# A change to a kernel

A Trainium2 kernel in raw Bass. Each change is traced through the code before it is run; then its result is given, and at the end why.

## The inputs

From the reference program:

~~~python
kernel_name = 'mk_lm_tower_d1_tok_ids512_r4_483175'
~~~

The reference program's inputs, by name, type and shape:

~~~text
x: int32 [2, 1024]
L0_tok_emb_table: float32 [125, 128]
L0_tok_conv_w: float32 [128, 4, 2]
L0_attn_Wq: float32 [512, 128]
L0_attn_Wk: float32 [512, 128]
L0_attn_Wv: float32 [512, 128]
L0_attn_Wo: float32 [128, 512]
L0_ffn_ln_g: float32 [128]
L0_ffn_ln_b: float32 [128]
L0_ffn_attn_w: float32 [128, 128]
L0_ffn_attn_b: float32 [128]
L0_ffn_gate_w: float32 [8, 128]
L0_ffn_fc1_w: float32 [8, 512, 128]
L0_ffn_fc1_b: float32 [8, 512]
L0_ffn_fc2_w: float32 [8, 128, 512]
L0_ffn_fc2_b: float32 [8, 128]
L0_ffn_next_w: float32 [128, 128]
L0_ffn_next_b: float32 [128]
~~~

## The kernel

This version passes the check below. Parts that the changes do not touch are left out, as marked.

~~~python
from contextlib import ExitStack
import concourse.bass as bass
from concourse import mybir
F32 = mybir.dt.float32
F32R = mybir.dt.float32r
BF16 = mybir.dt.bfloat16
I32 = mybir.dt.int32
ALU = mybir.AluOpType
ACT = mybir.ActivationFunctionType
AX = mybir.AxisListType
C = 128
B, S = 2, 1024
HEADS, D = 8, 64
PAIRS = HEADS // 2
STEPS = B * PAIRS
CHUNK = 128
NCH = B * S // CHUNK
KCH = S // CHUNK
GROUP = 4
NG = NCH // GROUP
E, HID = 8, 512
HC = HID // 128
TAPS = 2
EPS = 1e-5
SCALE = float(D) ** -0.5
BANK = 512
SLOTS = 3
QUARTERS = 4
POOL_ADDS = 6
def prologue_order():
    return [("q",), ("k",)] + [("max", h, qc) for h in range(2) for qc in range(KCH)] + [("rows",)]
def step_order(prepare):
    maxes = [("max", h, qc) for h in range(2) for qc in range(KCH)]
    between = {0: [("q",), ("k",)]}
    at = 0
    for kc, n in zip(range(1, KCH), (1, 3, 3, 3, 2, 2, 2)):
        between[kc] = maxes[at:at + n]
        at += n
    order = []
    for kc in range(KCH):
        extra = between[kc] if prepare else []
        order += [("exp", kc, 0)] + extra[:1] + [("exp", kc, 1)] + extra[1:]
        if kc:
            order.append(("pv", kc - 1))
    if prepare:
        order.append(("rows",))
    return order + [("pv", KCH - 1), ("den",)]
PROLOGUE = prologue_order()
ITEMS = len([i for i in step_order(True) if i[0] != "pv"])
assert ITEMS % SLOTS == 0
def numbered(prologue, prepare=True):
    n = 0
    for item in (PROLOGUE if prologue else step_order(prepare)):
        if item[0] == "pv":
            yield item, None
        else:
            yield item, n
            n += 1
def item_count(s, n):
    return n + 1 if s is None else s * ITEMS + (len(PROLOGUE) + n + 1)
def slot_of(s_prologue, n):
    return (n if s_prologue else len(PROLOGUE) + n) % SLOTS
def adds_before_reuse(kc):
    return kc - 1 if kc < 2 else max(kc - 2, 1)
def build(nc, x, emb, conv_w, wq, wk, wv, wo, ln_g, ln_b, attn_w, attn_b,
          fc1_w, fc1_b, fc2_w, fc2_b, next_w, next_b, out):
    VOCAB = emb.shape[0]
    with ExitStack() as ctx:
        def sem(name):
            return ctx.enter_context(nc.semaphore(name))
        def sb(name, shape, dt=F32, scope=ctx):
            return scope.enter_context(nc.sbuf_tensor(name, shape, dt))
        slots = [ctx.enter_context(nc.psum_tensor(f"slot{i}", [128, 2 * BANK], F32)) for i in range(SLOTS)]
        acc_o = ctx.enter_context(nc.psum_tensor("acc_o", [128, 2 * BANK], F32))
        def bank(k):
            t = slots[k // 2] if k < 2 * SLOTS else acc_o
            return t[:, (k % 2) * BANK:(k % 2 + 1) * BANK]
        ident = sb("ident", [128, 128])
        ones64 = sb("ones64", [128, D])
        iota_i = sb("iota_i", [128, 1], I32)
        iota_f = sb("iota_f", [128, 1])
        eps = sb("eps", [128, 1])
        group_mask = sb("group_mask", [128, 32])
        chunk_mask = sb("chunk_mask", [KCH, KCH, CHUNK], BF16)
        woT = sb("woT", [128, PAIRS, C])
# ... lines 86 to 90 left out
        rstd = sb("rstd", [128, GROUP])
        residual = sb("residual", [128, NCH, C])
        attn_out = sb("attn_out", [128, STEPS, S])
        v_all = sb("v_all", [128, STEPS, KCH, 2 * D])
        with ExitStack() as front:
            emb_sb = sb("emb_sb", [VOCAB, C], F32, front)
            conv_sb = sb("conv_sb", [C, 4, TAPS], F32, front)
# ... lines 98 to 101 left out
            wvR = sb("wvR", [C, HEADS * D], F32R, front)
            wvL = sb("wvL", [C, HEADS * D], F32R, front)
            raw_small = sb("raw_small", [128, 2, C], F32, front)
            raw_bias = sb("raw_bias", [43, C], F32, front)
        with ExitStack() as att:
            sums = [sb(f"sums{h}", [128, S], F32, att) for h in range(2)]
            den_sb = sb("den_sb", [128, S], F32, att)
            o_sb = sb("o_sb", [128, S], F32, att)
            wqk = sb("wqk", [C, PAIRS, 2, 2 * D], F32, att)
            xR = sb("xR", [C, B * S], F32R, att)
            xL = sb("xL", [C, B * S], F32R, att)
            w_stR = sb("w_stR", [C, 2, 2 * D], F32R, att)
            w_stL = sb("w_stL", [C, 2, 2 * D], F32R, att)
            q_full = [[sb(f"q_full{p}{h}", [128, S], F32R, att) for h in range(2)] for p in range(2)]
            q_max = [[sb(f"q_max{p}{h}", [128, S], F32R, att) for h in range(2)] for p in range(2)]
            k_round = [[sb(f"k_round{p}{h}", [128, S], F32R, att) for h in range(2)] for p in range(2)]
            k_rest = [[sb(f"k_rest{p}{h}", [128, S], F32R, att) for h in range(2)] for p in range(2)]
            v_st = [sb(f"v_st{p}", [128, KCH, 2 * D], F32, att) for p in range(2)]
            probs = [[sb(f"probs{h}{i}", [128, S], F32, att) for i in range(2)] for h in range(2)]
            maxes = [sb(f"maxes{h}", [128, KCH], F32, att) for h in range(2)]
        fc1T = sb("fc1T", [128, E, HC, C])
        fc2T = sb("fc2T", [128, E, HC, C])
# ... lines 124 to 135 left out
        PAD = 2 * NCH * C
# ... lines 137 to 141 left out
        FCN = E * HC * C
# ... lines 143 to 156 left out
        xt_filled, x_rounded, x_rest = sem("xt_filled"), sem("x_rounded"), sem("x_rest")
        v_filled, v_even_sb, v_odd_sb = sem("v_filled"), sem("v_even_sb"), sem("v_odd_sb")
        ln_stats, ln_aggr, ln_std, ln_rstd, ln_out = (sem(n) for n in ("ln_stats", "ln_aggr", "ln_std", "ln_rstd", "ln_out"))
        pads_made = sem("pads_made")
        filled = sem("filled")
        pv_done = sem("pv_done")
        exped = sem("exped")
        rounded = sem("rounded")
        split = sem("split")
        maxed = sem("maxed")
        rows_made = sem("rows_made")
        summed = [sem("summed_a"), sem("summed_b")]
        den_copied = sem("den_copied")
        o_copied = sem("o_copied")
        inverted = sem("inverted")
        normalised = sem("normalised")
        w_staged = sem("w_staged")
        v_staged = sem("v_staged")
        wo_filled, h1_made, nt_filled, normT_made = sem("wo_filled"), sem("h1_made"), sem("nt_filled"), sem("normT_made")
        xa_filled, xa_made = sem("xa_filled"), sem("xa_made")
        fct_filled, fct_even_sb, fct_odd_sb = sem("fct_filled"), sem("fct_even_sb"), sem("fct_odd_sb")
        hid_filled, hid_made, y_filled, y_made = sem("hid_filled"), sem("hid_made"), sem("y_filled"), sem("y_made")
        z_filled, z_biased, z_made, out_made = sem("z_filled"), sem("z_biased"), sem("z_made"), sem("out_made")
        def release(item, s, v):
            kind = item[0]
            if kind == "exp":
                return exped, s * 2 * KCH + (2 * item[1] + item[2] + 1)
            if kind in "qk":
                return split, v * 4 + (2 if kind == "q" else 4)
            if kind == "max":
                return maxed, v * 2 * KCH + (KCH * item[1] + item[2] + 1)
            if kind == "rows":
                return rows_made, v * 2 + 2
            return den_copied, s + 1
        out_d = out.rearrange("b (e p) c -> e p b c", p=CHUNK)
        block = ctx.enter_context(nc.Block())
        @block.sync
        def _(sp):
            for b in range(B):
                sp.dma_start(ids[:, b * S:(b + 1) * S], x[b:b + 1, :].partition_broadcast(VOCAB)
                             .rearrange("p a n -> p (a n)")).then_inc(ids_loaded, 16)
            sp.dma_start(raw_w[:, 2], wv.rearrange("(r p) c -> p r c", p=128)).then_inc(w_loaded, 16)
            sp.dma_start(raw_wo, wo.rearrange("c (r e) -> c r e", e=128)).then_inc(w_loaded, 16)
            sp.dma_start(raw_small[:, 0, :], attn_w).then_inc(small_loaded, 16)
            sp.dma_start(raw_small[:, 1, :], next_w).then_inc(small_loaded, 16)
            sp.dma_start(raw_bias[0:32, :], fc1_b.rearrange("e (r p) -> (e r) p", p=128)).then_inc(small_loaded, 16)
            sp.dma_start(raw_bias[32:40, :], fc2_b).then_inc(small_loaded, 16)
            for i, vec in enumerate((ln_g, ln_b, attn_b)):
                sp.dma_start(raw_bias[40 + i:41 + i, :], vec.rearrange("(a c) -> a c", a=1)).then_inc(small_loaded, 16)
            sp.dma_start(next_b_row[:, :], next_b.rearrange("(a c) -> a c", a=1).partition_broadcast(128)
                         .rearrange("p a c -> p (a c)")).then_inc(small_loaded, 16)
            sp.wait_ge(v_staged, STEPS)
            for e in range(0, E, 2):
                sp.dma_start(raw_fc1[:, e:e + 2], fc1_w[e:e + 2].rearrange("e (r p) c -> p e r c", p=128)).then_inc(fc_loaded, 16)
                sp.dma_start(raw_fc2[:, e:e + 2], fc2_w[e:e + 2].rearrange("e d (r c) -> d e r c", c=C)).then_inc(fc_loaded, 16)
            for e in range(E):
                sp.wait_ge(out_made, e + 1)
                sp.dma_start(out_d[e], out_sb[e % 2][:, :, :]).then_inc(out_stored[e % 2], 16)
            for stored in out_stored:
                sp.wait_ge(stored, 16 * E // 2)
        @block.tensor
        def _(pe):
# ... lines 219 to 233 left out
            pe.wait_ge(tables_sb, 2)
            pe.matmul(bank(7)[0:VOCAB, 0:TAPS * C], embT[:, :], convT[:, :], start=True, stop=True).then_inc(folded_ready, 1)
            pe.wait_ge(small_loaded, 16 * 8)
            for i in range(2):
# ... lines 238 to 254 left out
            for g in range(NG):
# ... lines 256 to 268 left out
                for j in range(GROUP):
                    t = g * GROUP + j
                    if t >= 4:
                        pe.wait_ge((v_even_sb, v_odd_sb)[t % 2], (t - 4) // 2 + 1)
                    rows = slice(t * CHUNK, (t + 1) * CHUNK)
                    for i, (xs, ws) in enumerate(((xR, wvR), (xL, wvR), (xR, wvL))):
                        last = pe.matmul(bank(4 + t % 4), xs[:, rows], ws[:, :], start=(i == 0), stop=(i == 2))
                    last.then_inc(v_filled, 1)
            def prep_item(item, slot, p, v, token0):
                kind = item[0]
                if kind in "qk":
                    if kind == "q":
                        pe.wait_ge(w_staged, v * 2 + 2)
                    w = "qk".index(kind)
                    for half in range(2):
                        cols = bass.ds(token0 + half * BANK, BANK)
                        for i, (ws, xs) in enumerate(((w_stR, xR), (w_stL, xR), (w_stR, xL))):
                            last = pe.matmul(slot[:, half * BANK:(half + 1) * BANK], ws[:, w, :], xs[:, cols],
                                             start=(i == 0), stop=(i == 2))
                elif kind == "max":
                    _, h, qc = item
                    if h == 0 and qc == 0:
                        pe.wait_ge(split, v * 4 + 4)
                    for half in range(2):
                        cols = slice(half * BANK, (half + 1) * BANK)
                        last = pe.matmul(slot[:, cols], q_full[p][h][:, qc * CHUNK:(qc + 1) * CHUNK],
                                         k_round[p][h][:, cols], start=True, stop=True)
                else:
                    pe.wait_ge(maxed, v * 2 * KCH + 2 * KCH)
                    for h in range(2):
                        last = pe.transpose(slot[0:KCH, h * BANK:h * BANK + CHUNK], maxes[h][:, :], ident[:, :])
                last.then_inc(filled, 1)
            def pe_step(s, p, prepare, s_is_first=False):
                v = s + 1
                token0 = (v // PAIRS) * S if prepare else 0
                plan = list(numbered(False, prepare))
                if s_is_first:
                    earlier = [(i, n, None, 0) for i, n in numbered(True)]
# ... lines 307 to 309 left out
                for item, n in plan:
                    if n is None:
                        kc = item[1]
                        pe.wait_ge(exped, s * 2 * KCH + (2 * kc + 2))
                        if kc == 0:
                            pe.wait_ge(v_staged, s + 1)
                            if not s_is_first:
                                pe.wait_ge(o_copied, s)
                        for half in range(2):
                            cols = slice(half * BANK, (half + 1) * BANK)
                            for h in range(2):
                                last = pe.matmul(acc_o[h * D:(h + 1) * D, cols], v_st[p][:, kc, h * D:(h + 1) * D],
                                                 probs[h][kc % 2][:, cols], start=(kc == 0), stop=(kc == KCH - 1))
                        last.then_inc(pv_done, 1)
                        continue
                    slot = slots[slot_of(False, n)]
                    pe.wait_ge(*emptied[n])
                    emptied.append(release(item, s, v))
                    if item[0] == "exp":
                        _, kc, h = item
                        if kc == 0:
                            pe.wait_ge(rows_made, s * 2 + (h + 1))
                        keys = slice(kc * CHUNK, (kc + 1) * CHUNK)
                        for i, (ks, qs) in enumerate(((k_round, q_full), (k_rest, q_max))):
                            for half in range(2):
                                cols = slice(half * BANK, (half + 1) * BANK)
                                last = pe.matmul(slot[:, cols], ks[p][h][:, keys], qs[p][h][:, cols],
                                                 start=(i == 0), stop=(i == 1))
                        last.then_inc(filled, 1)
                    elif item[0] == "den":
                        for h in range(2):
                            pe.wait_ge(summed[h], (s + 1) * (KCH - 1))
                        for half in range(2):
                            cols = slice(half * BANK, (half + 1) * BANK)
                            for h in range(2):
                                last = pe.matmul(slot[h * D:(h + 1) * D, cols], ones64[:, :], sums[h][:, cols],
                                                 start=True, stop=True)
                        last.then_inc(filled, 1)
                    else:
                        prep_item(item, slot, 1 - p, v, token0)
            pe.wait_ge(v_even_sb, NCH // 2)
            pe.wait_ge(v_odd_sb, NCH // 2)
            pe.wait_ge(pads_made, 1)
            emptied = []
            for item, n in numbered(True):
                if n >= SLOTS:
                    pe.wait_ge(*emptied[n - SLOTS])
                emptied.append(release(item, 0, 0))
                prep_item(item, slots[slot_of(True, n)], 0, 0, 0)
            pe_step(0, 0, True, s_is_first=True)
            with pe.Fori(1, STEPS - 2, 2) as it:
                pe_step(it, 1, True)
                pe_step(it + 1, 0, True)
            pe_step(STEPS - 1, 1, False)
            def fct(k):
                if k >= 4:
                    pe.wait_ge((fct_even_sb, fct_odd_sb)[k % 2], (k - 4) // 2 + 1)
                pe.wait_ge(fc_loaded, 16 * 2 * E // 2)
                raw = raw_fc1 if k % 2 == 0 else raw_fc2
                for r in range(HC):
                    last = pe.transpose(bank(k % 4)[:, r * C:(r + 1) * C], raw[:, k // 2, r, :], ident[:, :])
                last.then_inc(fct_filled, 1)
            pe.wait_ge(o_copied, STEPS)
            pe.wait_ge(den_copied, STEPS)
            for g in range(NG):
                if g < NG // B:
                    pe.wait_ge(normalised, PAIRS)
                else:
                    if g == NG // B:
                        for k in range(4):
                            fct(k)
                    pe.wait_ge(normalised, STEPS)
                for j in range(GROUP):
                    b, kc = divmod(g * GROUP + j, KCH)
# ... lines 384 to 403 left out
            def hidden(e):
                if e == 0:
                    pe.wait_ge(fct_even_sb, E)
                    pe.wait_ge(fct_odd_sb, E)
                    pe.wait_ge(xa_made, NG)
                if e >= SLOTS:
                    pe.wait_ge(hid_made, HC * (e - SLOTS + 1))
                toks = xaT[:, :].rearrange("c (b n) -> c b n", b=B)[:, :, e * CHUNK:(e + 1) * CHUNK]
                slot = slots[e % SLOTS][:, :].rearrange("p (r b n) -> p r b n", r=HC, b=B)
                for r in range(HC):
                    last = pe.matmul(slot[:, r], fc1T[:, e, r, :], toks, start=True, stop=True)
                last.then_inc(hid_filled, 1)
            def second(e):
                pe.wait_ge(hid_made, HC * (e + 1))
                if e >= 2:
                    pe.wait_ge(z_biased, e - 1)
                for r in range(HC):
                    last = pe.matmul(acc_o[:, (e % 2) * BANK:(e % 2) * BANK + B * CHUNK], fc2T[:, e, r, :],
                                     hidT[e % 2][:, r, :], start=(r == 0), stop=(r == HC - 1))
                last.then_inc(y_filled, 1)
            def third(e):
                pe.wait_ge(y_made, e + 1)
                for b in range(B):
                    o = (e % 2) * BANK + B * CHUNK + b * C
                    last = pe.matmul(acc_o[:, o:o + C], yT[e % 2][:, b * CHUNK:(b + 1) * CHUNK], next_wT,
                                     start=True, stop=True)
                last.then_inc(z_filled, 1)
# ... lines 431 to 438 left out
        def _(act):
# ... lines 440 to 443 left out
            for w in range(2):
                act.wait_ge(turned, 2 + w)
                src = bank(1 + w).rearrange("c (r n) -> c r n", n=128)
                act.copy(wqk[:, :, w, :], src).then_inc(weights_sb, 1)
            act.wait_ge(turned, 4)
            act.copy(wvR[:, :], bank(3)).then_inc(weights_sb, 2)
            act.wait_ge(turned, 5)
            act.copy(woT[:, :, :], bank(4).rearrange("p (r c) -> p r c", c=C)).then_inc(weights_sb, 2)
            def ln_sqrt(n):
                act.wait_ge(ln_aggr, GROUP * (n + 1))
                act.activation(std[:, :], mv[:, :, 1], ACT.Sqrt, bias=eps[:, 0:1]).then_inc(ln_std, 1)
            def relu(g):
                act.wait_ge(conv_filled, g + 1)
                act.activation(h0[:, g * GROUP:(g + 1) * GROUP, :],
                               bank(g % 2).rearrange("p (t c) -> p t c", c=C), ACT.Relu).then_inc(h0_made, 1)
# ... lines 459 to 461 left out
            for g in range(NG):
                ln_sqrt(g)
                act.wait_ge(xt_filled, g + 1)
                act.copy(xR[:, g * BANK:(g + 1) * BANK], bank(2 + g % 2)).then_inc(x_rounded, 1)
                if g + 2 < NG:
                    relu(g + 2)
                for j in range(0, GROUP, 2):
                    b, kc = divmod(g * GROUP + j, KCH)
                    act.wait_ge(v_filled, g * GROUP + j + 1)
                    act.copy(v_all[:, b * PAIRS:(b + 1) * PAIRS, kc, :],
                             bank(4 + j).rearrange("p (r d) -> p r d", r=PAIRS)).then_inc(v_even_sb, 1)
            def act_item(item, n, count, slot, p, s, first):
                kind = item[0]
                if kind == "exp":
                    _, kc, h = item
                    act.wait_ge(filled, count)
                    if not (first and kc < 2):
                        act.wait_ge(pv_done, s * KCH + (kc - 1))
                        act.wait_ge(summed[h], s * (KCH - 1) + adds_before_reuse(kc))
                    act.activation(probs[h][kc % 2][:, :], slot[:, :], ACT.Exp, scale=SCALE).then_inc(exped, 1)
                elif kind in "qk":
                    act.wait_ge(filled, count)
                    for h in range(2):
                        part = slot[h * D:(h + 1) * D, :]
                        tops = (q_full[p][h][0:D, :], q_max[p][h][0:D, :]) if kind == "q" else \
                            (k_round[p][h][0:D, :], k_round[p][h][D:128, :])
                        for top in tops:
                            act.copy(top, part).then_inc(rounded, 1)
                elif kind == "den":
                    act.wait_ge(pv_done, s * KCH + KCH)
                    if not first:
                        act.wait_ge(normalised, s)
                    act.copy(o_sb[:, :], acc_o[:, :]).then_inc(o_copied, 1)
                    act.wait_ge(filled, count)
                    act.copy(den_sb[:, :], slot[:, :]).then_inc(den_copied, 1)
            def act_step(s, p, prepare, first=False):
                for item, n in numbered(False, prepare):
                    if n is not None:
                        act_item(item, n, item_count(s, n), slots[slot_of(False, n)],
                                 p if item[0] == "exp" else 1 - p, s, first)
            act.wait_ge(pads_made, 1)
            for item, n in numbered(True):
                act_item(item, n, item_count(None, n), slots[slot_of(True, n)], 0, 0, True)
            act_step(0, 0, True, first=True)
            with act.Fori(1, STEPS - 2, 2) as it:
                act_step(it, 1, True)
                act_step(it + 1, 0, True)
            act_step(STEPS - 1, 1, False)
            def fct_copy(k):
                act.wait_ge(fct_filled, k + 1)
                act.copy(fc1T[:, k // 2, :, :], bank(k % 4).rearrange("p (r c) -> p r c", c=C)).then_inc(fct_even_sb, 1)
            def norm_t(g):
                act.wait_ge(nt_filled, g + 1)
                if g >= 2:
                    act.wait_ge(xa_filled, g - 1)
                act.activation(normT[g % 2][:, :], bank(4 + g), ACT.Identity, bias=b_col, scale=g_col).then_inc(normT_made, 1)
            def xa_copy(g):
                act.wait_ge(xa_filled, g + 1)
                act.activation(xaT[:, g * BANK:(g + 1) * BANK], bank(4 + g), ACT.Identity, bias=attn_b_col).then_inc(xa_made, 1)
            act.wait_ge(o_copied, STEPS)
            for what, i in (("ln", 0), ("fct", 0), ("fct", 2), ("ln", 1), ("fct", 4), ("fct", 6), ("nt", 0),
                            ("ln", 2), ("fct", 8), ("xa", 0), ("nt", 1), ("fct", 10),
# ... lines 524 to 548 left out
        def _(dve):
# ... lines 550 to 553 left out
            for t in range(TAPS):
                dve.tensor_tensor(conv_diag[:, t, :].rearrange("o (g i) -> o g i", i=4),
                                  conv_sb[:, :, t].unsqueeze(1).broadcast_to([C, 32, 4]),
                                  group_mask[:, :].unsqueeze(2).broadcast_to([C, 32, 4]), ALU.mult).then_inc(diag_made, 1)
            dve.wait_ge(iota_cast, 1)
            dve.wait_ge(ids_loaded, 16 * B)
# ... lines 560 to 567 left out
            dve.wait_ge(weights_sb, 4)
            dve.tensor_tensor(wvL[:, :], bank(3), wvR[:, :].bitcast(F32), ALU.subtract).then_inc(wv_rest, 1)
            dve.wait_ge(turned, 6)
            dve.tensor_copy(small[:, :], bank(5)[:, 0:2 * C + 43]).then_inc(small_sb, 1)
            def layernorm(n, src, dst):
# ... lines 573 to 579 left out
                dve.wait_ge(ln_std, n + 1)
                dve.reciprocal(rstd[:, :], std[:, :]).then_inc(ln_rstd, 1)
                dve.wait_ge(ln_rstd, n + 1)
                for j in range(GROUP):
                    dve.tensor_scalar(dst[:, j, :], src[:, j, :], mv[:, j, 0:1], rstd[:, j:j + 1],
                                      ALU.subtract, ALU.mult).then_inc(ln_out, 1)
            for g in range(NG):
                own = slice(g * GROUP, (g + 1) * GROUP)
# ... lines 588 to 590 left out
                dve.tensor_tensor(xL[:, g * BANK:(g + 1) * BANK], bank(2 + g % 2),
                                  xR[:, g * BANK:(g + 1) * BANK].bitcast(F32), ALU.subtract).then_inc(x_rest, 1)
                for j in range(1, GROUP, 2):
                    b, kc = divmod(g * GROUP + j, KCH)
                    dve.wait_ge(v_filled, g * GROUP + j + 1)
                    dve.tensor_copy(v_all[:, b * PAIRS:(b + 1) * PAIRS, kc, :],
                                    bank(4 + j).rearrange("p (r d) -> p r d", r=PAIRS)).then_inc(v_odd_sb, 1)
            def stage_w(v):
                src = wqk[:, v % PAIRS, :, :]
                dve.tensor_copy(w_stR[:, :, :], src).then_inc(w_staged, 1)
                dve.wait_ge(w_staged, v * 2 + 1)
                dve.tensor_tensor(w_stL[:, :, :], src, w_stR[:, :, :].bitcast(F32), ALU.subtract).then_inc(w_staged, 1)
            def dve_item(item, count, slot, p, s, v, first):
                kind = item[0]
                if kind == "exp":
                    _, kc, h = item
                    if h == 1 and kc >= POOL_ADDS:
                        dve.wait_ge(exped, s * 2 * KCH + (2 * kc + 1))
                        dve.wait_ge(summed[0], s * (KCH - 1) + (kc - 1))
                        dve.tensor_tensor(sums[0][:, :], sums[0][:, :], probs[0][kc % 2][:, :], ALU.add).then_inc(summed[0], 1)
                elif kind in "qk":
                    for h in range(2):
                        part = slot[h * D:(h + 1) * D, :]
                        if kind == "q":
                            dve.wait_ge(rounded, v * 8 + (2 * h + 2))
                            dve.tensor_tensor(q_full[p][h][D:128, :], part, q_full[p][h][0:D, :].bitcast(F32),
                                              ALU.subtract).then_inc(split, 1)
                        else:
                            dve.wait_ge(rounded, v * 8 + (2 * h + 6))
                            dve.tensor_tensor(k_rest[p][h][0:D, :], part, k_round[p][h][0:D, :].bitcast(F32),
                                              ALU.subtract).then_inc(split, 1)
                elif kind == "max":
                    _, h, qc = item
                    dve.wait_ge(filled, count)
                    dve.reduce_max(maxes[h][:, qc:qc + 1], slot[:, :], AX.X).then_inc(maxed, 1)
                elif kind == "rows":
                    dve.wait_ge(filled, count)
                    for h in range(2):
                        dve.tensor_tensor(q_max[p][h][D:D + KCH, :].rearrange("c (a n) -> c a n", a=KCH),
                                          slot[0:KCH, h * BANK:h * BANK + CHUNK].unsqueeze(1)
                                          .broadcast_to([KCH, KCH, CHUNK]),
                                          chunk_mask[:, :, :], ALU.mult).then_inc(rows_made, 1)
            def invert(s, i):
                dve.wait_ge(den_copied, s + 1)
                cols = slice(i * S // QUARTERS, (i + 1) * S // QUARTERS)
                dve.reciprocal(den_sb[:, cols], den_sb[:, cols]).then_inc(inverted, 1)
            def dve_step(s, p, prepare, first=False):
                quarters = list(range(0 if first else QUARTERS))
                for item, n in numbered(False, prepare):
                    if quarters and item[0] == "exp" and item[2] == 1:
                        invert(s - 1, quarters.pop(0))
                    if n is not None:
                        dve_item(item, item_count(s, n), slots[slot_of(False, n)], 1 - p, s, s + 1, first)
                    if item == ("max", 0, 2):
                        stage_w(s + 2)
            dve.wait_ge(pads_made, 1)
            stage_w(0)
            for item, n in numbered(True):
                dve_item(item, item_count(None, n), slots[slot_of(True, n)], 0, 0, 0, True)
                if item == ("max", 0, 2):
                    stage_w(1)
            dve_step(0, 0, True, first=True)
            with dve.Fori(1, STEPS - 2, 2) as it:
                dve_step(it, 1, True)
                dve_step(it + 1, 0, True)
            dve_step(STEPS - 1, 1, False)
            for i in range(QUARTERS):
                invert(STEPS - 1, i)
            def fct_copy(k):
                dve.wait_ge(fct_filled, k + 1)
                dve.tensor_copy(fc2T[:, k // 2, :, :], bank(k % 4).rearrange("p (r c) -> p r c", c=C)).then_inc(fct_odd_sb, 1)
            for g in range(NG):
                own = slice(g * GROUP, (g + 1) * GROUP)
                dve.wait_ge(wo_filled, g + 1)
                dve.wait_ge(residual_made, NG)
                dve.tensor_tensor(residual[:, own, :], bank(4 + g).rearrange("p (t c) -> p t c", c=C),
                                  residual[:, own, :], ALU.add).then_inc(h1_made, 1)
# ... lines 668 to 672 left out
            for e in range(E + 1):
# ... lines 674 to 677 left out
                if e >= 1:
# ... lines 679 to 682 left out
                    dve.tensor_tensor(z_pre[i][:, :, :],
                                      acc_o[:, i * BANK + B * CHUNK:(i + 1) * BANK].rearrange("p (b c) -> p b c", b=B),
                                      next_b_row[:, :].unsqueeze(1).broadcast_to([128, B, C]), ALU.add).then_inc(z_biased, 1)
        @block.gpsimd
        def _(pool):
            pool.memset(ident[:, :], 0.0).then_inc(zeroed, 1)
            pool.memset(chunk_mask[:, :, :], 0.0).then_inc(zeroed, 1)
            pool.memset(group_mask[:, :], 1.0).then_inc(zeroed, 1)
            pool.memset(ones64[:, :], 1.0)
            pool.memset(eps[:, :], EPS)
            pool.iota(iota_i[:, :], pattern=[[0, 1]], base=0, channel_multiplier=1)
            pool.wait_ge(zeroed, 3)
            pool.affine_select(out=group_mask[:, :], in_=group_mask[:, :], compare_op=ALU.is_ge, fill=0.0, base=0,
                               pattern=[[-4, 32]], channel_multiplier=1).then_inc(zeroed, 1)
            pool.wait_ge(zeroed, 4)
# ... lines 698 to 702 left out
                               pattern=[[-1, KCH], [0, CHUNK]], channel_multiplier=1)
            for p in range(2):
                for h in range(2):
                    pool.memset(q_max[p][h][:, :].bitcast(F32), 0.0)
                    last = pool.memset(k_rest[p][h][:, :].bitcast(F32), 1.0)
            last.then_inc(pads_made, 1)
            def stage_v(v, p):
                pool.tensor_copy(v_st[p][:, :, :], v_all[:, v, :, :]).then_inc(v_staged, 1)
            for g in range(NG):
                own = slice(g * GROUP, (g + 1) * GROUP)
                pool.wait_ge(ln_out, GROUP * (g + 1))
                pool.wait_ge(onehot_made, B + 1)
                pool.tensor_tensor(residual[:, own, :], h0[:, own, :], x1[:, own, :], ALU.add).then_inc(residual_made, 1)
            pool.wait_ge(v_even_sb, NCH // 2)
            pool.wait_ge(v_odd_sb, NCH // 2)
            stage_v(0, 0)
            def normalise(s):
                pool.wait_ge(inverted, s * QUARTERS + QUARTERS)
                pool.tensor_tensor(attn_out[:, s, :], o_sb[:, :], den_sb[:, :], ALU.mult).then_inc(normalised, 1)
            def pool_step(s, p, prepare, first=False):
                for kc in range(1, KCH):
                    if kc == 6 and not first:
                        normalise(s - 1)
                    for h in range(2):
                        if h == 0 and kc >= POOL_ADDS:
                            continue
                        pool.wait_ge(exped, s * 2 * KCH + (2 * kc + h + 1))
                        if kc == 1 and not first:
                            pool.wait_ge(den_copied, s)
                        if kc > 1:
                            pool.wait_ge(summed[h], s * (KCH - 1) + (kc - 1))
                        before = probs[h][0] if kc == 1 else sums[h]
                        pool.tensor_tensor(sums[h][:, :], before[:, :], probs[h][kc % 2][:, :], ALU.add).then_inc(summed[h], 1)
                    if prepare and kc == 1:
                        if not first:
                            pool.wait_ge(pv_done, s * KCH)
                        stage_v(s + 1, 1 - p)
            pool_step(0, 0, True, first=True)
            with pool.Fori(1, STEPS - 2, 2) as it:
                pool_step(it, 1, True)
                pool_step(it + 1, 0, True)
            pool_step(STEPS - 1, 1, False)
            normalise(STEPS - 1)
            h1 = residual[:, :, :].rearrange("p (b e) c -> p b e c", b=B)
            for e in range(E):
# ... lines 748 to 751 left out
_INS = ["x", "L0_tok_emb_table", "L0_tok_conv_w", "L0_attn_Wq", "L0_attn_Wk", "L0_attn_Wv", "L0_attn_Wo",
        "L0_ffn_ln_g", "L0_ffn_ln_b", "L0_ffn_attn_w", "L0_ffn_attn_b", "L0_ffn_fc1_w", "L0_ffn_fc1_b",
        "L0_ffn_fc2_w", "L0_ffn_fc2_b", "L0_ffn_next_w", "L0_ffn_next_b"]
_OUT = ((2, 1024, 128), "float32")
def kernel(**inputs):
# ... lines 757 to 761 left out
    for name in _INS:
        a = np.ascontiguousarray(inputs[name])
        arrays[f"in_{name}"] = a
        args.append(nc.dram_tensor(f"in_{name}", a.shape, mybir.dt.from_np(a.dtype), kind="ExternalInput").ap())
    args.append(nc.dram_tensor("out_h", _OUT[0], mybir.dt.from_np(np.dtype(_OUT[1])), kind="ExternalOutput").ap())
# ... lines 767 to 770 left out
~~~

## The check

Each version is built for the chip and then run in the instruction-level simulator with its race detector on. The run must end, and the outputs must be finite and agree with the reference within bounds. A version can fail by a data race, a semaphore race, a deadlock, NaN or inf, wrong values, a read of memory that it has not written, or a refusal by the build. The simulator fills memory that was never written with NaN and refuses most reads of bytes that still belong to an earlier tile.

## Change 1, to the kernel above

~~~diff
--- before.py
+++ after.py
@@ -25,8 +25,7 @@
 SCALE = float(D) ** -0.5
 BANK = 512
 SLOTS = 3
-QUARTERS = 4
-POOL_ADDS = 6
+POOL_ADDS = 4
 def prologue_order():
     return [("q",), ("k",)] + [("max", h, qc) for h in range(2) for qc in range(KCH)] + [("rows",)]
 def step_order(prepare):
@@ -76,7 +75,7 @@
             t = slots[k // 2] if k < 2 * SLOTS else acc_o
             return t[:, (k % 2) * BANK:(k % 2 + 1) * BANK]
         ident = sb("ident", [128, 128])
-        ones64 = sb("ones64", [128, D])
+        ones32 = sb("ones32", [128, 32])
         iota_i = sb("iota_i", [128, 1], I32)
         iota_f = sb("iota_f", [128, 1])
         eps = sb("eps", [128, 1])
@@ -105,7 +104,10 @@
             raw_bias = sb("raw_bias", [43, C], F32, front)
         with ExitStack() as att:
             sums = [sb(f"sums{h}", [128, S], F32, att) for h in range(2)]
-            den_sb = sb("den_sb", [128, S], F32, att)
+            den_sb = sb("den_sb", [128, BANK], F32, att)
+            den_flat = sb("den_flat", [128, 2 * S // 128], F32, att)
+            inv_flat = sb("inv_flat", [128, 2 * S // 128], F32, att)
+            inv_sb = sb("inv_sb", [128, S], F32, att)
             o_sb = sb("o_sb", [128, S], F32, att)
             wqk = sb("wqk", [C, PAIRS, 2, 2 * D], F32, att)
             xR = sb("xR", [C, B * S], F32R, att)
@@ -168,7 +170,10 @@
         summed = [sem("summed_a"), sem("summed_b")]
         den_copied = sem("den_copied")
         o_copied = sem("o_copied")
+        den_spread = sem("den_spread")
         inverted = sem("inverted")
+        inv_stored = sem("inv_stored")
+        inv_loaded = sem("inv_loaded")
         normalised = sem("normalised")
         w_staged = sem("w_staged")
         v_staged = sem("v_staged")
@@ -182,12 +187,13 @@
             if kind == "exp":
                 return exped, s * 2 * KCH + (2 * item[1] + item[2] + 1)
             if kind in "qk":
-                return split, v * 4 + (2 if kind == "q" else 4)
+                return split, v * 8 + (4 if kind == "q" else 8)
             if kind == "max":
                 return maxed, v * 2 * KCH + (KCH * item[1] + item[2] + 1)
             if kind == "rows":
                 return rows_made, v * 2 + 2
             return den_copied, s + 1
+        inv_dram = nc.dram_tensor("inv_scratch", [128, 2 * S // 128], F32, kind="Internal").ap()
         out_d = out.rearrange("b (e p) c -> e p b c", p=CHUNK)
         block = ctx.enter_context(nc.Block())
         @block.sync
@@ -205,10 +211,25 @@
                 sp.dma_start(raw_bias[40 + i:41 + i, :], vec.rearrange("(a c) -> a c", a=1)).then_inc(small_loaded, 16)
             sp.dma_start(next_b_row[:, :], next_b.rearrange("(a c) -> a c", a=1).partition_broadcast(128)
                          .rearrange("p a c -> p (a c)")).then_inc(small_loaded, 16)
+            def spread(s):
+                sp.wait_ge(den_copied, s + 1)
+                sp.dma_start(den_flat[:, :], den_sb[0:128:32, :]).then_inc(den_spread, 16)
+                sp.wait_ge(inverted, s + 1)
+                sp.dma_start(inv_dram[:, :], inv_flat[:, :]).then_inc(inv_stored, 16)
+                sp.wait_ge(inv_stored, s * 16 + 16)
+                for h in range(2):
+                    sp.dma_start(inv_sb[h * D:(h + 1) * D, :],
+                                 inv_dram[h * 64:(h + 1) * 64, :].rearrange("(a p) n -> a (p n)", a=1)
+                                 .partition_broadcast(D).rearrange("p a n -> p (a n)")).then_inc(inv_loaded, 16)
+            spread(0)
+            with sp.Fori(1, STEPS - 2, 2) as it:
+                spread(it)
+                spread(it + 1)
             sp.wait_ge(v_staged, STEPS)
             for e in range(0, E, 2):
                 sp.dma_start(raw_fc1[:, e:e + 2], fc1_w[e:e + 2].rearrange("e (r p) c -> p e r c", p=128)).then_inc(fc_loaded, 16)
                 sp.dma_start(raw_fc2[:, e:e + 2], fc2_w[e:e + 2].rearrange("e d (r c) -> d e r c", c=C)).then_inc(fc_loaded, 16)
+            spread(STEPS - 1)
             for e in range(E):
                 sp.wait_ge(out_made, e + 1)
                 sp.dma_start(out_d[e], out_sb[e % 2][:, :, :]).then_inc(out_stored[e % 2], 16)
@@ -288,7 +309,7 @@
                 elif kind == "max":
                     _, h, qc = item
                     if h == 0 and qc == 0:
-                        pe.wait_ge(split, v * 4 + 4)
+                        pe.wait_ge(split, v * 8 + 8)
                     for half in range(2):
                         cols = slice(half * BANK, (half + 1) * BANK)
                         last = pe.matmul(slot[:, cols], q_full[p][h][:, qc * CHUNK:(qc + 1) * CHUNK],
@@ -339,11 +360,11 @@
                     elif item[0] == "den":
                         for h in range(2):
                             pe.wait_ge(summed[h], (s + 1) * (KCH - 1))
-                        for half in range(2):
-                            cols = slice(half * BANK, (half + 1) * BANK)
-                            for h in range(2):
-                                last = pe.matmul(slot[h * D:(h + 1) * D, cols], ones64[:, :], sums[h][:, cols],
-                                                 start=True, stop=True)
+                        for h in range(2):
+                            for half in range(2):
+                                quad = 32 * (2 * h + half)
+                                last = pe.matmul(slot[quad:quad + 32, 0:BANK], ones32[:, :],
+                                                 sums[h][:, half * BANK:(half + 1) * BANK], start=True, stop=True)
                         last.then_inc(filled, 1)
                     else:
                         prep_item(item, slot, 1 - p, v, token0)
@@ -482,18 +503,15 @@
                 elif kind in "qk":
                     act.wait_ge(filled, count)
                     for h in range(2):
-                        part = slot[h * D:(h + 1) * D, :]
-                        tops = (q_full[p][h][0:D, :], q_max[p][h][0:D, :]) if kind == "q" else \
-                            (k_round[p][h][0:D, :], k_round[p][h][D:128, :])
-                        for top in tops:
-                            act.copy(top, part).then_inc(rounded, 1)
+                        act.copy((q_full if kind == "q" else k_round)[p][h][0:D, :],
+                                 slot[h * D:(h + 1) * D, :]).then_inc(rounded, 1)
                 elif kind == "den":
                     act.wait_ge(pv_done, s * KCH + KCH)
                     if not first:
                         act.wait_ge(normalised, s)
                     act.copy(o_sb[:, :], acc_o[:, :]).then_inc(o_copied, 1)
                     act.wait_ge(filled, count)
-                    act.copy(den_sb[:, :], slot[:, :]).then_inc(den_copied, 1)
+                    act.copy(den_sb[:, :], slot[:, 0:BANK]).then_inc(den_copied, 1)
             def act_step(s, p, prepare, first=False):
                 for item, n in numbered(False, prepare):
                     if n is not None:
@@ -509,6 +527,8 @@
             act_step(STEPS - 1, 1, False)
             def fct_copy(k):
                 act.wait_ge(fct_filled, k + 1)
+                if k == 0:
+                    act.wait_ge(normalised, STEPS)
                 act.copy(fc1T[:, k // 2, :, :], bank(k % 4).rearrange("p (r c) -> p r c", c=C)).then_inc(fct_even_sb, 1)
             def norm_t(g):
                 act.wait_ge(nt_filled, g + 1)
@@ -609,16 +629,15 @@
                         dve.wait_ge(summed[0], s * (KCH - 1) + (kc - 1))
                         dve.tensor_tensor(sums[0][:, :], sums[0][:, :], probs[0][kc % 2][:, :], ALU.add).then_inc(summed[0], 1)
                 elif kind in "qk":
+                    whole = q_full if kind == "q" else k_round
                     for h in range(2):
                         part = slot[h * D:(h + 1) * D, :]
-                        if kind == "q":
-                            dve.wait_ge(rounded, v * 8 + (2 * h + 2))
-                            dve.tensor_tensor(q_full[p][h][D:128, :], part, q_full[p][h][0:D, :].bitcast(F32),
-                                              ALU.subtract).then_inc(split, 1)
-                        else:
-                            dve.wait_ge(rounded, v * 8 + (2 * h + 6))
-                            dve.tensor_tensor(k_rest[p][h][0:D, :], part, k_round[p][h][0:D, :].bitcast(F32),
-                                              ALU.subtract).then_inc(split, 1)
+                        top = whole[p][h][0:D, :].bitcast(F32)
+                        rest = q_full[p][h][D:128, :] if kind == "q" else k_rest[p][h][0:D, :]
+                        again = q_max[p][h][0:D, :] if kind == "q" else k_round[p][h][D:128, :]
+                        dve.wait_ge(rounded, v * 4 + (h + (1 if kind == "q" else 3)))
+                        dve.tensor_tensor(rest, part, top, ALU.subtract).then_inc(split, 1)
+                        dve.tensor_copy(again, top).then_inc(split, 1)
                 elif kind == "max":
                     _, h, qc = item
                     dve.wait_ge(filled, count)
@@ -630,20 +649,28 @@
                                           slot[0:KCH, h * BANK:h * BANK + CHUNK].unsqueeze(1)
                                           .broadcast_to([KCH, KCH, CHUNK]),
                                           chunk_mask[:, :, :], ALU.mult).then_inc(rows_made, 1)
-            def invert(s, i):
-                dve.wait_ge(den_copied, s + 1)
-                cols = slice(i * S // QUARTERS, (i + 1) * S // QUARTERS)
-                dve.reciprocal(den_sb[:, cols], den_sb[:, cols]).then_inc(inverted, 1)
+            def invert(s):
+                dve.wait_ge(den_spread, s * 16 + 16)
+                dve.reciprocal(inv_flat[:, :], den_flat[:, :]).then_inc(inverted, 1)
+            def stage_v(v, p):
+                dve.tensor_copy(v_st[p][:, :, :], v_all[:, v, :, :]).then_inc(v_staged, 1)
             def dve_step(s, p, prepare, first=False):
-                quarters = list(range(0 if first else QUARTERS))
                 for item, n in numbered(False, prepare):
-                    if quarters and item[0] == "exp" and item[2] == 1:
-                        invert(s - 1, quarters.pop(0))
+                    if item == ("pv", 0):
+                        if not first:
+                            invert(s - 1)
+                        if prepare:
+                            if not first:
+                                dve.wait_ge(pv_done, s * KCH)
+                            stage_v(s + 1, 1 - p)
                     if n is not None:
                         dve_item(item, item_count(s, n), slots[slot_of(False, n)], 1 - p, s, s + 1, first)
                     if item == ("max", 0, 2):
                         stage_w(s + 2)
             dve.wait_ge(pads_made, 1)
+            dve.wait_ge(v_even_sb, NCH // 2)
+            dve.wait_ge(v_odd_sb, NCH // 2)
+            stage_v(0, 0)
             stage_w(0)
             for item, n in numbered(True):
                 dve_item(item, item_count(None, n), slots[slot_of(True, n)], 0, 0, 0, True)
@@ -654,10 +681,11 @@
                 dve_step(it, 1, True)
                 dve_step(it + 1, 0, True)
             dve_step(STEPS - 1, 1, False)
-            for i in range(QUARTERS):
-                invert(STEPS - 1, i)
+            invert(STEPS - 1)
             def fct_copy(k):
                 dve.wait_ge(fct_filled, k + 1)
+                if k == 1:
+                    dve.wait_ge(normalised, STEPS)
                 dve.tensor_copy(fc2T[:, k // 2, :, :], bank(k % 4).rearrange("p (r c) -> p r c", c=C)).then_inc(fct_odd_sb, 1)
             for g in range(NG):
                 own = slice(g * GROUP, (g + 1) * GROUP)
@@ -688,7 +716,7 @@
             pool.memset(ident[:, :], 0.0).then_inc(zeroed, 1)
             pool.memset(chunk_mask[:, :, :], 0.0).then_inc(zeroed, 1)
             pool.memset(group_mask[:, :], 1.0).then_inc(zeroed, 1)
-            pool.memset(ones64[:, :], 1.0)
+            pool.memset(ones32[:, :], 1.0)
             pool.memset(eps[:, :], EPS)
             pool.iota(iota_i[:, :], pattern=[[0, 1]], base=0, channel_multiplier=1)
             pool.wait_ge(zeroed, 3)
@@ -706,19 +734,14 @@
                     pool.memset(q_max[p][h][:, :].bitcast(F32), 0.0)
                     last = pool.memset(k_rest[p][h][:, :].bitcast(F32), 1.0)
             last.then_inc(pads_made, 1)
-            def stage_v(v, p):
-                pool.tensor_copy(v_st[p][:, :, :], v_all[:, v, :, :]).then_inc(v_staged, 1)
             for g in range(NG):
                 own = slice(g * GROUP, (g + 1) * GROUP)
                 pool.wait_ge(ln_out, GROUP * (g + 1))
                 pool.wait_ge(onehot_made, B + 1)
                 pool.tensor_tensor(residual[:, own, :], h0[:, own, :], x1[:, own, :], ALU.add).then_inc(residual_made, 1)
-            pool.wait_ge(v_even_sb, NCH // 2)
-            pool.wait_ge(v_odd_sb, NCH // 2)
-            stage_v(0, 0)
             def normalise(s):
-                pool.wait_ge(inverted, s * QUARTERS + QUARTERS)
-                pool.tensor_tensor(attn_out[:, s, :], o_sb[:, :], den_sb[:, :], ALU.mult).then_inc(normalised, 1)
+                pool.wait_ge(inv_loaded, s * 32 + 32)
+                pool.tensor_tensor(attn_out[:, s, :], o_sb[:, :], inv_sb[:, :], ALU.mult).then_inc(normalised, 1)
             def pool_step(s, p, prepare, first=False):
                 for kc in range(1, KCH):
                     if kc == 6 and not first:
@@ -733,10 +756,6 @@
                             pool.wait_ge(summed[h], s * (KCH - 1) + (kc - 1))
                         before = probs[h][0] if kc == 1 else sums[h]
                         pool.tensor_tensor(sums[h][:, :], before[:, :], probs[h][kc % 2][:, :], ALU.add).then_inc(summed[h], 1)
-                    if prepare and kc == 1:
-                        if not first:
-                            pool.wait_ge(pv_done, s * KCH)
-                        stage_v(s + 1, 1 - p)
             pool_step(0, 0, True, first=True)
             with pool.Fori(1, STEPS - 2, 2) as it:
                 pool_step(it, 1, True)
~~~

### Trace

1. The hunks in order.
- Constants: `QUARTERS` goes, and `POOL_ADDS` becomes 4.
- `ones64` becomes `ones32` [128,32].
- `den_sb` halves to [128,512]; `den_flat` and `inv_flat` [128,16] and `inv_sb` [128,1024] are new.
- New semaphores are `den_spread`, `inv_stored` and `inv_loaded`. The `split` release counts double, and `inv_dram` is added in DRAM.
- SP gains `spread(s)` for every step.
- PE: the `split` wait changes, and the den matmuls write four quadrants of one bank.
- ACT: one q/k copy per head, a den copy of 512 columns, and a `normalised` wait in `fct_copy`.
- DVE: the second q/k copy, one `invert`, `stage_v`, and a wait in `fct_copy`.
- Pool: loses `stage_v`; `normalise` reads `inv_sb`.

2. `POOL_ADDS = 4`. Pool adds head 0 for kc 1..3 and DVE for kc 4..7, seven in all, so `(s + 1) * (KCH - 1)` holds. DVE at kc=4 waits `summed[0]` >= 7s+3, which Pool's kc=3 add gives. Pool skips h=0 from kc 4, so the two never increment from the same state. In the next step, Pool's kc=1 write of `sums[0]` waits `den_copied` s, which follows the den matmul that waited for all seven adds. The order closes.

3. `split` and `rounded` counts. Per v, DVE makes 2 increments for each of two heads for q and again for k: 8. For v=0, q releases at 4 and k at 8; for v=3, at 28 and 32. ACT gives 2 for q and 2 for k. DVE waits 4v+1 and 4v+2 for q, 4v+3 and 4v+4 for k. Every wait has its own increment.

4. Is `again` written before PE reads it? `dve.tensor_copy(again, top)` is counted in `split`, and PE waits `split, v * 8 + 8` before the first max. The input `top` was written by ACT and waited for through `rounded`, so it is not a DVE read-after-write. The output is an F32R tensor and the value is already rounded. PE's older reads of that parity precede the q matmuls whose `filled` gates ACT's copy. Partitions D:128 from 0:D is one SBUF input with a shifted output, 64 partitions each. The pads were set before `pads_made`.

5. PSUM banks during q/k. While DVE subtracts head 0 (partitions 0-63), ACT may copy head 1 (64-127). The Trainium skill's PSUM page says that different quadrants of one bank may be accessed together. DVE touches head 1 only after its `rounded` increment.

6. The den matmuls. `quad` is 0, 32, 64, 96, with output [32,512], one bank, and `ones32` as [128,32] stationary. Each `start=True` clears only its own quadrant, so no group destroys another. The TensorE page allows column starts 0/32/64/96. ACT copies all 128 written partitions, so no unwritten PSUM is read.

7. Layout of the spread. `den_sb[0:128:32, :]` is 4 rows of 512, row 2h+half. `den_flat` is 128 by 16, also 2048 elements. In order, row r fills partitions 32r..32r+31, so head h holds partitions 64h..64h+63. The load flattens `inv_dram[h * 64:(h + 1) * 64, :]` to 1024 values and broadcasts them to 64 partitions. That is the order of queries that `normalise` needs, and `acc_o` has head h on the same partitions. The two sides' shapes [128,16] and [4,512] differ, while element counts agree; no printed line shows the builder rejecting this. The source steps partitions in dim 0 only. This stays a small build risk.

8. Reuse of the new buffers, for step 3 after step 2.
- `inv_flat`: `invert(3)` waits `den_spread` 64. SP issues that DMA only after `sp.wait_ge(inv_stored, 48)`, so the store has read it.
- `den_flat`: SP waited `inverted` 3 before going on.
- `den_sb`: ACT's den copy of step 3 follows `normalised` 3, which follows `inv_loaded` 96 and so the earlier spread.
- `inv_dram` and `inv_sb`: spread(3) starts at `den_copied` 4, after `normalised` 3, which needs both step 2 loads complete and the multiply done.

All four are ordered.

9. Could the two loads on `inv_loaded` satisfy a wait early? Pool waits 32s+32, the sum of both, and the next pair is issued only after that wait has passed. `den_spread` and `inv_stored` have one DMA in flight each. The store is waited for before the loads, as the DMA page requires between dependent DMAs.

10. Does the new chain hang? At DVE's ("pv", 0) in step s, `invert(s-1)` needs `den_copied` s. ACT issues that at the end of step s-1, needing `normalised` s-1 and `filled` of den. PE's den needs adds that DVE has already issued. Step 0 skips both. Pool's `normalise(s-1)` at kc 6 is after that inversion, and ACT's den of step s waits for it. SP's loop runs 1..6 like the others. The fc loads sit before `spread(7)`, but `v_staged` 8 comes in DVE step 6. No cycle.

11. `stage_v` on DVE. The removed Pool waits were `v_even_sb`, `v_odd_sb` and `pv_done, s * KCH`; all three reappear on DVE. Copy v=s+1 goes to parity 1-p, last read by step s-1, finished at pv_done 8s. PE waits `v_staged, s + 1`. SP's overwrite of `v_all`'s space, if `raw_fc1` and `raw_fc2` lie there (left out), still follows `v_staged` 8.

12. Aliasing after `att`. `fc1T` takes 16384 bytes from the start of that scope: `sums` 8192, `den_sb` 2048, flats 128, `inv_sb` to 14464, then `o_sb` to 18560. `fc2T` starts at 16384 and overlaps the tail of `o_sb`. Is either written while `normalise(7)` reads? ACT at k=0 and DVE at k=1 both wait `normalised, STEPS`. Its supply is DVE's `invert(7)`, placed before `fct_copy`, and SP's `spread(7)`. Neither depends on those copies. Tensors allocated after `fc2T` start at 32768, past `o_sb`. Front tensors share the scope's start; `wqk` and `xR` only move upward by 2176 bytes.

13. Space. The `att` scope is 8192+2048+128+4096+4096+4096+16384+2048+65536+8192+16384+64 = 131264 bytes. The printed persistent tensors are 512+128+12+128+2048+2048+16+8192+32768+32768 = 78620. That gives 209884 of about 212992, with lines 86 to 90 unseen. `small` is about 1196 and `next_b_row` 512, giving about 211600, so it fits narrowly. The total cannot be completed from the printed lines.

14. Weighing. Counts, buffer reuse and the final aliasing close on printed waits. The riskiest new access is the rewrite of `inv_dram` beside the previous broadcast loads, closed by `act.wait_ge(normalised, s)` ahead of `den_copied`. What remains is build risk: the tight space and the unequal DMA shapes. The forecast is a pass.

Verdict before the run: it passes the check (chance of passing: 82 in 100).

### Result

The version passed the check.

## Why change 1 passed

A near version failed with a data race:

~~~text
RaceCondition: Single-core race (core 0)
WRITE(fc2T) without proper synchronization with prior op READ(o_sb) which is Pool instruction #115, but this WRITE is only synchronized with Pool instructions through #114.
Prior Instruction I-3301 :  PL TensorTensor wait:S[inv_loaded]>=256 out=[dt.float32@attn_out_set+7168:[[8192, 128], [1, 1024]]] in=[dt.float32@o_sb_set:[[1024, 128], [1, 1024]], dt.float32@inv_sb_set:[[1024, 128], [1, 1024]]] op=AluOpType.mult  update:S[normalised]++1
Current Instruction I-2846 : DVE TensorCopy wait:S[fct_filled]>=2 out=[dt.float32@fc2T_set:[[4096, 128], [1, 512]]] in=[dt.float32@slot0_set+512:[[1024, 128], [1, 512]]]  update:S[fct_odd_sb]++1
~~~

From that version to this one:

~~~diff
--- before.py
+++ after.py
@@ -528,4 +528,6 @@
             def fct_copy(k):
                 act.wait_ge(fct_filled, k + 1)
+                if k == 0:
+                    act.wait_ge(normalised, STEPS)
                 act.copy(fc1T[:, k // 2, :, :], bank(k % 4).rearrange("p (r c) -> p r c", c=C)).then_inc(fct_even_sb, 1)
             def norm_t(g):
@@ -683,4 +685,6 @@
             def fct_copy(k):
                 dve.wait_ge(fct_filled, k + 1)
+                if k == 1:
+                    dve.wait_ge(normalised, STEPS)
                 dve.tensor_copy(fc2T[:, k // 2, :, :], bank(k % 4).rearrange("p (r c) -> p r c", c=C)).then_inc(fct_odd_sb, 1)
             for g in range(NG):
~~~

The easiest place to break was the reuse of attention scratch at the end. The change moves `o_sb` upward. `sums` (8192 bytes), `den_sb` (2048), the two flats (128) and `inv_sb` (4096) put it at bytes 14464 to 18560 of the scope. `fc1T` and `fc2T` are 16384 bytes each, so `fc2T` starts inside `o_sb`. Before the change, `o_sb` covered 12288 to 16384 and ended where `fc2T` begins.

In the near version, `dve.tensor_copy(fc2T[:, k // 2, :, :], ...)` waited only for `fct_filled` 2. Its first write covers 16384 to 18432. The message names this write, I-2846, against I-3301, the last `normalise`, which reads `o_sb` after `inv_loaded` 256. DVE was synchronised with Pool only through #114, and the multiply is #115. The lines that differ add `dve.wait_ge(normalised, STEPS)` at k=1. That value is reached only when the eighth multiply completes.

The matching ACT wait at k=0 also covers the end of `fc1T`, which overlaps `inv_sb` and `o_sb`; a version with only one of the two waits is not run.

The rule is that a write to reused bytes that another engine last read needs a wait that covers that read, directly or through a chain of waits. It comes from the message; the overlap comes from the printed allocation order. The new DMA chain holds through `inv_stored`, `inv_loaded` and `normalised`.

On a chip. No chip run of this version is shown, and a pass in the simulator leaves that open.

The trace in hindsight. The forecast was right. Step 12 decided it: it placed `o_sb` at 14464 to 18560, saw `fc2T` start at 16384, and closed the overlap with both `normalised` waits. Recounted and correct: `split` 28 and 32 at v=3, `den_spread` 64, `inv_loaded` 96, and the sums 131264, 78620 and 209884. Step 14 named `inv_dram` as the riskiest access, while the near version failed at the aliasing of step 12. The result settles two doubts for this build and simulator: the [4,512] to [128,16] DMA of step 7 and the space of step 13. Step 11 (`raw_fc1` over `v_all`), step 12 (tensors after `fc2T`) and step 13 rested partly on left-out lines.

To carry over. When a change resizes or adds buffers in a scope whose space is reused later, recompute byte ranges for every later tensor and check that its first write waits for the last reader of each buffer it now overlaps.
